# Selective-scan (Mamba) block with conditioned normalisation, followed by linear attention

A Trainium2 kernel in raw Bass, and a series of changes to it. Each change is traced through the code, then its result is given.

Each of the eight batches is cut into sixteen scan units, four channel groups by four groups of states, and every compute engine runs its own unrolled loop over the unit number g. Pool (VectorE for unit 0) multiplies `dtu` by `Br` into one of ten `hs` slots, VectorE scans it against the decays in the two-slot `ring`, and the product with `Cr` is made by VectorE or, for the units that `by_pool` names, by Pool five trips later. TensorE adds the states of a channel group into the PSUM tile `YT` with identity transposes, and VectorE gates the finished group in `gate_y`. Projections, normalisations and the attention of neighbouring batches are hung on fixed slots of the same loops. Only counting semaphores such as `s_y_acc`, `s_scan_done` and `s_ygT_ready` order the engines.

## The inputs

The reference program's inputs, by name, type and shape:

~~~text
x: float32 [8, 256, 256]
cond_2048: float32 [8, 512]
mask_BxSx1_fk1: float32 [8, 256, 1]
L0_cond_ln_g: float32 [256]
L0_cond_ln_b: float32 [256]
L0_cond_ada_w: float32 [768, 512]
L0_cond_ada_b: float32 [768]
L0_cond_in_proj_w: float32 [1024, 256]
L0_cond_conv_w: float32 [512, 4]
L0_cond_conv_b: float32 [512]
L0_cond_x_proj_w: float32 [96, 512]
L0_cond_dt_proj_w: float32 [512, 64]
L0_cond_dt_proj_b: float32 [512]
L0_cond_A_log: float32 [512, 16]
L0_cond_D_param: float32 [512]
L0_cond_out_proj_w: float32 [256, 512]
L1_cond_ln_w: float32 [256]
L1_cond_ln_b: float32 [256]
L1_cond_Wq: float32 [256, 256]
L1_cond_bq: float32 [256]
L1_cond_Wk: float32 [256, 256]
L1_cond_bk: float32 [256]
L1_cond_Wv: float32 [256, 256]
L1_cond_bv: float32 [256]
L1_cond_W_emb: float32 [512, 512]
L1_cond_b_emb: float32 [512]
L1_cond_ln2_w: float32 [256]
L1_cond_ln2_b: float32 [256]
L1_cond_W_out: float32 [256, 256]
L1_cond_b_out: float32 [256]
~~~

## The kernel

This version passes the check below. Parts that the changes do not touch are left out, as marked.

~~~python
from contextlib import ExitStack
import concourse.bass as bass
from concourse import mybir
F32 = mybir.dt.float32
BF16 = mybir.dt.bfloat16
ALU = mybir.AluOpType
ACT = mybir.ActivationFunctionType
AX = mybir.AxisListType
P = 128
NB, T, D, DI, N = 8, 256, 256, 512, 16
RANK, TAPS, HEADS = 64, 4, 8
DH = D // HEADS
KC = 512 // P
KD = D // P
DC = DI // P
TC = T // P
NQ = 4
UPC = N // NQ
U = DC * UPC
NU = NQ * T
EPS = 1e-5
BIG = 1e37
MASKED = 1e6
DBUF, XBUF = 10, 3
BEHIND = 5
THIRDS = (0, 64, 96)
SPLIT = THIRDS[-1] + 1
ONES_ROW = RANK + 2 * N
LAST_B = NB - 1
NROW = (4 * D + NB * T) // P
COLS = {}
_at = 0
for _name, _n in (("A_log", DC * N), ("conv_w", DC * TAPS), ("conv_b", DC), ("D_par", DC), ("ln_g", KD),
                  ("ln_b", KD), ("ada_b", 2 * KD), ("emb_b", 2 * KD), ("ln1_w", KD), ("ln1_b", KD), ("ln2_w", KD),
                  ("ln2_b", KD), ("mask", NB * TC),
                  ("bias_rows", 4 * D // P), ("mask_rows", NB * T // P)):
    COLS[_name] = (_at, _at + _n)
    _at += _n
NPAR = _at
FIRST, LAST = -26, NB * U + 26
def due(g, slot):
    b, at = divmod(g - slot, U)
    return b if at == 0 and 0 <= b < NB else None
def by_pool(g):
    return g % U in (1, 5, 9, 13) and g > 1
def pool_units(g):
    return sum(by_pool(i) for i in range(g))
def dve_units(g):
    return g - pool_units(g)
def summed_after(g):
    return g - 1 if g >= 1 and by_pool(g - 1) else None
def sums_until(g):
    return g + 2 if by_pool(g) else g if g >= 1 and by_pool(g - 1) else g + 1
def due_by(g, slot, by):
    if g == U + slot + by:
        return 1
    b = due(g, slot)
    return None if b == 1 else b
def due_soon(g, slot):
    if g == U + slot - 4:
        return 1
    b = due(g, slot)
    return None if b == 1 else b
def build(nc, a, out):
    ctx = ExitStack()
    with ctx:
        def sb(name, shape):
            return ctx.enter_context(nc.sbuf_tensor(name, shape, F32))
        def sbb(name, shape):
            return ctx.enter_context(nc.sbuf_tensor(name, shape, BF16))
        def ps(name, shape):
            return ctx.enter_context(nc.psum_tensor(name, shape, F32))
        def sem(name):
            return ctx.enter_context(nc.semaphore(name))
# ... lines 75 to 127 left out
        gate_dram = nc.dram_tensor("gate_rows", (NB, D), F32, kind="Internal").ap()
        rows_dram = nc.dram_tensor("rows_split", (3, 4 * D + NB * T), BF16, kind="Internal").ap()
        bc_dram = nc.dram_tensor("bc_rows", (2, 2 * N, T), F32, kind="Internal").ap()
# ... lines 131 to 133 left out
        PX = ps("PX", [P, 2, T])
        PY = ps("PY", [P, 2, T])
        PZ = ps("PZ", [P, 2, T])
# ... lines 137 to 249 left out
        def pcol(name, lo=0, hi=None):
            s, e = COLS[name]
            return par[:, s + lo:(e if hi is None else s + hi)]
        def xz_bank(b, h):
            if b == 0:
                return (PX, PY, PZ, ring[:, 0, 0:2, :])[h]
            return (PX, PY, PX, PY)[h] if b == 1 else PX
        def y_bank(b):
            return ring[:, 0, 0:2, :] if b == LAST_B else PY
        def z_bank(b):
            return ring[:, 0, 2:4, :] if b == LAST_B else PZ
        def v_bank(b):
            return ring[:, 1, 0:2, :] if b == LAST_B else PY
        def k_bank(b):
            return ring[:, 1, 2:4, :] if b == LAST_B else PZ
        def last_half(c):
            return (y_bank(LAST_B), PX)[c][:, 0, :]
        def xT_of(b):
            return xnT if b == LAST_B else xT
        def xh_of(b):
            return xhat if b == LAST_B else xh
        def flat(bank):
            return bank.rearrange("p e t -> p (e t)")
        def over_batches(col):
            return col.unsqueeze(2).to_broadcast([P, col.shape[1], NB])
        block = ctx.enter_context(nc.Block())
        @block.sync
        def _(sp):
            def load_x(b):
                if b >= XBUF:
                    sp.wait_ge(s_x1_ready, b - XBUF + 1)
                sp.dma_start(xg[:, b % XBUF], a["x"][b].rearrange("(c p) d -> p c d", p=P)).then_inc(
                    x_loaded[b % XBUF], 16)
            def broadcast_b(b, q):
                if b >= 1:
                    sp.wait_ge(s_dbu_ready, U * b - UPC + q)
                sp.dma_start(Br[:, NQ * q:NQ * q + NQ],
                             bc_dram[b % 2, NQ * q:NQ * q + NQ].unsqueeze(0).to_broadcast([P, NQ, T])).then_inc(b_loaded[q], 16)
# ... lines 288 to 312 left out
            def load_gate(b):
                if b >= 2:
                    sp.wait_ge(s_gated, b - 1)
                sp.dma_start(gate[:, b % 2, :], gate_dram[b].unsqueeze(0).to_broadcast([P, D])).then_inc(
                    gate_loaded[b % 2], 16)
            def store(b):
                sp.wait_ge(s_fin_ready, b + 1)
                sp.dma_start(out[b].rearrange("(c p) d -> p c d", p=P), fin[:, :, :]).then_inc(s_out_stored, 16)
            def load_seg(tile, src, seg, n, sem):
                sp.dma_start(tile, src[:, seg:seg + n].rearrange("(k p) e -> p k e", p=P)).then_inc(sem, 16)
# ... lines 323 to 340 left out
            for i, w in enumerate(("Wq", "Wk", "Wv", "W_out")):
                sp.dma_start(wqkvo[:, i], a[w].rearrange("(k p) e -> p k e", p=P)).then_inc(s_ld_post, 16)
            sp.dma_start(blockmask[:, :], a["blockmask"]).then_inc(s_ld_post, 16)
            load_x(2)
            sp.wait_ge(s_split_ready, 1)
# ... lines 346 to 348 left out
            sp.wait_ge(s_split_stored, 32)
            sp.wait_ge(s_pool_const, 8)
            for s, p in enumerate(THIRDS):
                sp.dma_start(rows3[p:p + 1, :], rows_dram[s].unsqueeze(0)).then_inc(s_rows_ready, 16)
# ... lines 353 to 370 left out
            sp.wait_ge(s_last_stored, 16 * TC)
        @block.gpsimd
        def _(pool):
            nc.gpsimd.memset(ones3[:, :], 0.0).then_inc(s_pool_const, 1)
            for i, p in enumerate(THIRDS):
                pool.wait_ge(s_pool_const, 1 + i)
                nc.gpsimd.memset(ones3[p:p + 1, :], 1.0).then_inc(s_pool_const, 1)
            pool.wait_ge(s_pool_const, 4)
            nc.gpsimd.memset(mhalf[:, :], -0.5).then_inc(s_pool_const, 1)
            pool.wait_ge(s_pool_const, 5)
            nc.gpsimd.memset(wdt[RANK:ONES_ROW, :], 0.0).then_inc(s_pool_const, 1)
            pool.wait_ge(s_pool_const, 6)
            nc.gpsimd.memset(xdbl[ONES_ROW:ONES_ROW + 1, :], 1.0).then_inc(s_pool_const, 1)
            pool.wait_ge(s_pool_const, 7)
            nc.gpsimd.memset(rows3[:, :], 0.0).then_inc(s_pool_const, 1)
            pool.wait_ge(s_pool_const, 8)
            def rstd(ready, b, mv, ve, rs, nb, ve_sem, rs_sem, nbp_sem):
                pool.wait_ge(ready, 2 * TC * (b + 1))
                nc.gpsimd.tensor_scalar(ve[:, :], mv[:, :, 1], EPS, None, ALU.add).then_inc(ve_sem, 1)
                pool.wait_ge(ve_sem, b + 1)
                nc.gpsimd.tensor_tensor(rs[:, :], ve[:, :], mhalf[:, :], ALU.pow).then_inc(rs_sem, 1)
                pool.wait_ge(rs_sem, 2 * b + 1)
                nc.gpsimd.tensor_tensor(nb[:, :], mv[:, :, 0], rs[:, :], ALU.mult).then_inc(nbp_sem, 1)
                pool.wait_ge(nbp_sem, b + 1)
                nc.gpsimd.tensor_scalar(nb[:, :], nb[:, :], -1.0, None, ALU.mult).then_inc(rs_sem, 1)
            def rstd0(b):
                if b >= 1:
                    pool.wait_ge(s_xhat_ready, TC * b)
                rstd(s_st0_ready, b, mv0, ve0, rs0, nb0, s_ve0_ready, s_rs0_ready, s_nbp0)
            def softplus_sum(b, h):
                pool.wait_ge(s_vln_ready, 2 * b + h + 1)
                half = slice(2 * h, 2 * h + 2)
                nc.gpsimd.tensor_tensor(dt[:, b % 2, half], dt[:, b % 2, half], vln[:, half], ALU.add).then_inc(
                    s_dt_sum, 1)
                pool.wait_ge(s_dt_sum, 2 * b + h + 1)
                nc.gpsimd.tensor_tensor(dtu[:, b % 2, half], dt[:, b % 2, half], u[:, b % 2, half],
                                        ALU.mult).then_inc(s_dtu_ready, 1)
                pool.wait_ge(s_dtu_ready, 2 * b + h + 1)
                nc.gpsimd.memset(dt[:, b % 2, half, 0:1], BIG).then_inc(s_dt_ready, 1)
            def softplus_0(b):
                if b >= 1:
                    softplus_sum(b, 0)
            def softplus_1(b):
                softplus_sum(b, 1)
            def inputs_of(b, i):
# ... lines 416 to 418 left out
                if g == 1:
                    pool.wait_ge(s_dtu_ready, 1)
                    pool.wait_ge(s_dt_ready, 1)
                if g == 5:
                    pool.wait_ge(s_emb_mm, 2)
                if dc == 0:
                    pool.wait_ge(b_loaded[q], 16 * (b + 1))
                if g >= DBUF:
                    pool.wait_ge(s_y_acc, sums_until(g - DBUF))
                nc.gpsimd.tensor_tensor(
                    hs[:, g % DBUF], dtu[:, b % 2, dc, :].unsqueeze(1).to_broadcast([P, NQ, T]),
                    Br[:, NQ * q:NQ * q + NQ, :], ALU.mult).then_inc(s_dbu_ready, 1)
            def states_times_c(b, i):
                g, q = U * b + i, i % UPC
                pool.wait_ge(s_scan_done, g + 1)
                if i < 2 * UPC:
                    pool.wait_ge(c_loaded[q], 16 * (b + 1))
                nc.gpsimd.tensor_tensor(hs[:, g % DBUF], hs[:, g % DBUF], Cr[:, NQ * q:NQ * q + NQ, :],
                                        ALU.mult).then_inc(s_hc_pool, 1)
            def residual(b):
                pool.wait_ge(s_gated, b + 1)
                nc.gpsimd.tensor_tensor(x1[:, b % 2], x1[:, b % 2], xg[:, b % XBUF], ALU.add).then_inc(s_x1_ready, 1)
            def rstd1(b):
                if b >= 1:
                    pool.wait_ge(s_xh_ready, TC * b)
                rstd(s_st1_ready, b, mv1, ve1, rs1, nb1, s_ve1_ready, s_rs1_ready, s_nbp1)
            def rstd2(b):
                if b >= 1:
                    pool.wait_ge(s_yh_ready, TC * b)
                rstd(s_st2_ready, b, mv2, ve2, rs2, nb2, s_ve2_ready, s_rs2_ready, s_nbp2)
            for g in range(FIRST, LAST):
                if 0 <= g < NB * U:
                    inputs_of(g // U, g % U)
                if 0 <= g - BEHIND < NB * U and by_pool(g - BEHIND):
                    states_times_c((g - BEHIND) // U, (g - BEHIND) % U)
                for slot, step in ((-17, rstd0), (-1, softplus_0), (3, softplus_1), (26, residual), (28, rstd1),
                                   (40, rstd2)):
                    b = due(g, slot)
                    if b is not None and not (b == LAST_B and slot > 20) and not (b == LAST_B - 1 and step is rstd2):
                        step(b)
            def last_rstd(c, mv, ve, rs, nb, st_sem, rs_sem):
                pool.wait_ge(st_sem, 4 * c + 4)
                nc.gpsimd.tensor_tensor(rs[:, c:c + 1], ve[:, c:c + 1], mhalf[:, c:c + 1], ALU.pow).then_inc(rs_sem, 1)
                pool.wait_ge(rs_sem, 2 * c + 1)
                nc.gpsimd.tensor_tensor(nb[:, c:c + 1], mv[:, c, 0:1], rs[:, c:c + 1], ALU.mult).then_inc(rs_sem, 1)
            pool.wait_ge(s_xh_ready, TC * LAST_B)
            last_rstd(0, mv1, ve1, rs1, nb1, s_last_st1, s_last_rs1)
            last_rstd(1, mv1, ve1, rs1, nb1, s_last_st1, s_last_rs1)
            rstd2(LAST_B - 1)
            pool.wait_ge(s_yh_ready, TC * LAST_B)
            last_rstd(0, mv2, ve2, rs2, nb2, s_last_st2, s_last_rs2)
            last_rstd(1, mv2, ve2, rs2, nb2, s_last_st2, s_last_rs2)
        @block.scalar
        def _(act):
            def setup():
                act.wait_ge(s_ld_par, 32)
                nc.scalar.activation(cT[:, :, :], cT[:, :, :], ACT.Silu).then_inc(s_sc_ready, 1)
                nc.scalar.activation(Aneg[:, :], pcol("A_log"), ACT.Exp).then_inc(s_aexp_ready, 1)
            def normalize(dst, src, rs, nb, ready, cs=range(TC)):
                for c in cs:
                    nc.scalar.activation(dst[:, c, :], src[:, c, :], ACT.Identity, bias=nb[:, c:c + 1],
                                         scale=rs[:, c:c + 1]).then_inc(ready, 1)
            def normalize0(b):
                act.wait_ge(s_rs0_ready, 2 * b + 2)
                if b >= 1:
                    act.wait_ge(s_xT_mm, b)
                normalize(xhat, xg[:, b % XBUF], rs0, nb0, s_xhat_ready)
            def modulated(b):
# ... lines 487 to 489 left out
                for k in range(KD):
                    nc.scalar.activation(xnT[:, k, :], PX[:, k, :], ACT.Identity, bias=m0b[:, k, b:b + 1],
                                         scale=m0s[:, k, b:b + 1]).then_inc(s_xn_ready, 1)
            def conv_last_tap(b, h):
                act.wait_ge(s_xz_mm, 4 * b + h + 1)
                if b >= 1:
                    act.wait_ge(s_dt_sum, 2 * b - 1 + h)
                for e in range(2):
                    dc = 2 * h + e
                    nc.scalar.activation(conv[:, dc, :], xz_bank(b, h)[:, e, :], ACT.Identity, bias=pcol("conv_b", dc, dc + 1),
                                         scale=pcol("conv_w", TAPS * dc + 3, TAPS * dc + 4)).then_inc(s_conv0_ready, 1)
            def copy_z(b):
                if b == 0:
                    return
                act.wait_ge(s_xz_mm, 4 * b + 3)
                if b >= 2:
                    act.wait_ge(s_ygT_ready, DC * (b - 1))
                nc.scalar.activation(zs[:, b % 2, 0, :], flat(xz_bank(b, 2)), ACT.Copy).then_inc(s_z_ready, 1)
            def silu_z_first(b):
                if b == 0:
                    act.wait_ge(s_xz_mm, 3)
                    nc.scalar.activation(zs[:, 0, 0, :], flat(PZ), ACT.Silu).then_inc(s_z_ready, 2)
                else:
                    act.wait_ge(s_z_ready, 3 * b + 1)
                    nc.scalar.activation(zs[:, b % 2, 0, :], zs[:, b % 2, 0, :], ACT.Silu).then_inc(s_z_ready, 1)
            def silu_z_second(b):
                act.wait_ge(s_xz_mm, 4 * b + 4)
                nc.scalar.activation(zs[:, b % 2, 1, :], flat(xz_bank(b, 3)), ACT.Silu).then_inc(s_z_ready, 1)
            def silu_u(b):
                act.wait_ge(s_tap_done, 3 * DC * (b + 1))
                if b >= 2:
                    act.wait_ge(s_uD_ready, DC * (b - 1))
                nc.scalar.activation(u[:, b % 2], conv[:, :, :], ACT.Silu).then_inc(s_u_ready, 1)
            def copy_xdbl(b):
                act.wait_ge(s_xp_mm, b + 1)
                if b >= 1:
                    act.wait_ge(s_bc_stored, 16 * b)
                nc.scalar.activation(xdbl[0:ONES_ROW, :], PX[0:ONES_ROW, 0, :], ACT.Copy).then_inc(s_xdbl_ready, 1)
# ... lines 528 to 538 left out
            def softplus_log(b, h):
                half = slice(2 * h, 2 * h + 2)
                act.wait_ge(s_vabs_ready, 2 * b + h + 1)
                nc.scalar.activation(vln[:, half], vln[:, half], ACT.Exp, scale=-1.0).then_inc(s_vexp_ready, 1)
                act.wait_ge(s_vexp_ready, 2 * b + h + 1)
                nc.scalar.activation(vln[:, half], vln[:, half], ACT.Ln, bias=1.0).then_inc(s_vln_ready, 1)
            def skip_term(b, dc):
                if DC * b + dc >= 2:
                    act.wait_ge(s_uD_added, DC * b + dc - 1)
                nc.scalar.activation(uD[:, dc % 2, :], u[:, b % 2, dc, :], ACT.Copy,
                                     scale=pcol("D_par", dc, dc + 1)).then_inc(s_uD_ready, 1)
            def decays(b, i):
                g, dc, q = U * b + i, i // UPC, i % UPC
# ... lines 552 to 565 left out
            def copy_yg(b):
                for h, bank in ((0, z_bank(b)), (1, y_bank(b))):
                    act.wait_ge(s_yback_mm, 2 * b + h + 1)
                    if b >= 1:
                        act.wait_ge(s_out_mm, b)
                    nc.scalar.activation(yg[:, 2 * h:2 * h + 2, :], bank[:, :, :], ACT.Copy).then_inc(s_yg_ready, 1)
            def normalize1(b):
                act.wait_ge(s_rs1_ready, 2 * b + 2)
                if b >= 1:
                    act.wait_ge(s_yT_mm, b)
                normalize(xh, x1[:, b % 2], rs1, nb1, s_xh_ready)
            def normalize2(b):
                act.wait_ge(s_rs2_ready, 2 * b + 2)
                act.wait_ge(s_x1T_mm, b + 1)
                normalize(xh, yq, rs2, nb2, s_yh_ready)
            def norm1(b):
# ... lines 582 to 584 left out
                for k in range(KD):
                    nc.scalar.activation(xT_of(b)[:, k, :], z_bank(b)[:, k, :], ACT.Identity, bias=pcol("ln1_b", k, k + 1),
                                         scale=pcol("ln1_w", k, k + 1)).then_inc(s_xT_ready, 1)
            def exp_q(b):
                act.wait_ge(s_qsub_ready, b + 1)
                nc.scalar.activation(qe[:, :, :], qe[:, :, :], ACT.Exp).then_inc(s_qe_ready, 1)
            def exp_k(b):
                act.wait_ge(s_kmax_ready, b + 1)
                for k in range(KD):
                    nc.scalar.activation(ke[:, k, :], k_bank(b)[:, k, :], ACT.Exp, bias=kmax[:, k:k + 1],
                                         accum_out=ksum[:, k:k + 1]).then_inc(s_ke_ready, 1)
            def mask_v(b):
                act.wait_ge(s_v_mm, b + 1)
                for c in range(TC):
                    nc.scalar.activation(vm[:, c, :], v_bank(b)[:, c, :], ACT.Copy,
                                         scale=pcol("mask", TC * b + c, TC * b + c + 1)).then_inc(s_v_ready, 1)
            def copy_qT(b):
                act.wait_ge(s_qT_mm, b + 1)
                nc.scalar.activation(qT[:, :, :], z_bank(b)[:, :, :], ACT.Copy).then_inc(s_qT_ready, 1)
            def copy_kT(b):
                act.wait_ge(s_kT_mm, b + 1)
                nc.scalar.activation(kT[:, :, :], PY[:, :, :], ACT.Copy).then_inc(s_kT_ready, 1)
            def silu_h(b):
                act.wait_ge(s_yT_mm, b + 1)
                act.wait_ge(s_emb_ready, 1 + 3 * KD)
                for k in range(KD):
                    nc.scalar.activation(xT_of(b)[:, k, :], z_bank(b)[:, k, :], ACT.Silu, bias=m1b[:, k, b:b + 1],
                                         scale=m1s[:, k, b:b + 1]).then_inc(s_hT_ready, 1)
            def last_normalize1(c):
                act.wait_ge(s_last_rs1, 2 * c + 2)
                normalize(xhat, x1[:, LAST_B % 2], rs1, nb1, s_xh_ready, (c,))
            def last_normalize2(c):
                act.wait_ge(s_last_rs2, 2 * c + 2)
                act.wait_ge(s_x1T_mm, NB)
                normalize(xhat, yq, rs2, nb2, s_yh_ready, (c,))
            def last_yg(dcs, bank):
                n = len(dcs)
                act.wait_ge(s_last_yback, dcs[-1] + 1)
                act.wait_ge(s_out_mm, LAST_B)
                nc.scalar.activation(yg[:, dcs[0]:dcs[0] + n, :], bank[:, 0:n, :], ACT.Copy).then_inc(s_last_yg, n)
            def last_copy_kT():
                act.wait_ge(s_kT_mm, NB)
                nc.scalar.activation(kT[:, :, :], PX[:, :, :], ACT.Copy).then_inc(s_kT_ready, 1)
            def last_steps():
                copy_qT(LAST_B - 1)
# ... lines 630 to 645 left out
            def conv_last_tap_0(b):
                conv_last_tap(b, 0)
            def conv_last_tap_1(b):
                conv_last_tap(b, 1)
            def softplus_parts_0(b):
                softplus_parts(b, 0)
            def softplus_parts_1(b):
                softplus_parts(b, 1)
# ... lines 654 to 663 left out
                    silu_h(b - 3)
                nc.scalar.preload_act_table_set("natural_log_exp_and_others")
            setup()
            for g in range(FIRST, NB * U):
                if 0 <= g < NB * U:
                    decays(g // U, g % U)
                for dc in range(DC):
                    b = due(g, UPC * dc - 2)
                    if b is not None:
                        skip_term(b, dc)
                if g == LAST_B * U + 14:
                    last_yg((2,), PX)
                for slot, step in ((-17, normalize0), (-16, modulated), (-15, conv_last_tap_0), (-14, conv_last_tap_1),
                                   (-11, copy_z), (-6, copy_xdbl), (-5, softplus_parts_0), (-3, softplus_parts_1),
                                   (19, copy_yg), (25, normalize1), (26, norm1), (30, exp_q), (30, exp_k), (31, mask_v), (32, copy_qT),
                                   (33, copy_kT), (38, normalize2)):
                    late = 1 if step in (conv_last_tap_0, conv_last_tap_1) else 0
                    b = due_soon(g, slot) if step is normalize0 else due_by(g, slot, late)
                    if b is not None:
                        step(b)
                if g == 1:
                    softplus_log(0, 1)
                if g == LAST_B * U + 13:
                    last_yg((0, 1), PX)
                if (g + 9) % U == 0 and 0 <= (g + 9) // U < NB + 3:
                    silus((g + 9) // U)
            last_steps()
        @block.vector
        def _(dve):
            V = nc.vector
            def stats(b, src, st, mv, ready):
                for c in range(TC):
                    V.bn_stats(st[:, c, :], src[:, c, :]).then_inc(ready, 1)
                for c in range(TC):
                    dve.wait_ge(ready, 2 * TC * b + TC)
                    V.bn_aggr(mv[:, c, :], st[:, c, :]).then_inc(ready, 1)
            def stats0(b):
                dve.wait_ge(x_loaded[b % XBUF], 16 * (b // XBUF + 1))
                if b >= 1:
                    dve.wait_ge(s_ve0_ready, b)
                stats(b, xg[:, b % XBUF], st0, mv0, s_st0_ready)
# ... lines 705 to 714 left out
            def first_inputs():
                dve.wait_ge(s_vln_ready, 1)
                V.tensor_tensor(dt[:, 0, 0:2], dt[:, 0, 0:2], vln[:, 0:2], ALU.add).then_inc(s_dt_sum, 1)
                dve.wait_ge(s_dt_sum, 1)
                V.tensor_tensor(dtu[:, 0, 0:2], dt[:, 0, 0:2], u[:, 0, 0:2], ALU.mult).then_inc(s_dtu_ready, 1)
                dve.wait_ge(s_dtu_ready, 1)
                V.memset(dt[:, 0, 0:2, 0:1], BIG).then_inc(s_dt_ready, 1)
                dve.wait_ge(b_loaded[0], 16)
                V.tensor_tensor(hs[:, 0], dtu[:, 0, 0, :].unsqueeze(1).to_broadcast([P, NQ, T]), Br[:, 0:NQ, :],
                                ALU.mult).then_inc(s_dbu_first, 1)
            def scan_unit(b, i):
                g = U * b + i
# ... lines 727 to 733 left out
                decays = ring[:, g % 2].rearrange("p n t -> p (n t)")
                V.tensor_tensor_scan(driven if by_pool(g) else decays, decays, driven, 0.0, ALU.mult, ALU.add).then_inc(
                    s_scan_done, 1)
                if by_pool(g):
                    return
                dve.wait_ge(s_scan_done, g + 1)
                if i < 2 * UPC:
                    dve.wait_ge(c_loaded[q], 16 * (b + 1))
                V.tensor_tensor(hs[:, g % DBUF], ring[:, g % 2], Cr[:, NQ * q:NQ * q + NQ, :], ALU.mult).then_inc(s_hc_dve, 1)
            def gate_y(b, dc):
                dve.wait_ge(s_y_acc, U * b + UPC * (dc + 1))
                dve.wait_ge(s_z_ready, 3 * b + 3)
                if b >= 1:
                    dve.wait_ge(s_yback_mm, 2 * b)
                V.tensor_tensor(ygT[:, :, P * dc:P * dc + P], YT[:, :, :], zs[:, b % 2, :, P * dc:P * dc + P],
                                ALU.mult).then_inc(s_ygT_ready, 1)
            def gate_x(b):
                dve.wait_ge(s_out_mm, b + 1)
# ... lines 752 to 754 left out
                V.tensor_tensor(x1[:, b % 2], PY[:, :, :], gate[:, b % 2, :].unsqueeze(1).to_broadcast([P, TC, D]),
                                ALU.mult).then_inc(s_gated, 1)
            def stats1(b):
                dve.wait_ge(s_x1_ready, b + 1)
                stats(b, x1[:, b % 2], st1, mv1, s_st1_ready)
            def max_qk(b):
                if b < LAST_B:
                    dve.wait_ge(s_q_mm, b + 1)
                heads = y_bank(b)[:, :, :].rearrange("p c (h e) -> p (c h) e", h=HEADS)
                if b == LAST_B:
                    dve.wait_ge(s_k_mm, b + 1)
                    V.tensor_reduce(kmax[:, :], k_bank(b)[:, :, :], AX.X, ALU.max, negate=True).then_inc(s_kmax_ready, 1)
                    dve.wait_ge(s_q_mm, b + 1)
                V.tensor_reduce(qmax[:, :, :].rearrange("p c h -> p (c h)"), heads, AX.X,
                                ALU.max).then_inc(s_qmax_ready, 1)
                if b < LAST_B:
                    dve.wait_ge(s_k_mm, b + 1)
                    V.tensor_reduce(kmax[:, :], PZ[:, :, :], AX.X, ALU.max, negate=True).then_inc(s_kmax_ready, 1)
                if b == LAST_B:
                    dve.wait_ge(s_yh_ready, TC * b)
                dve.wait_ge(s_qmax_ready, b + 1)
                V.tensor_tensor(qe[:, :, :].rearrange("p c (h e) -> p (c h) e", h=HEADS), heads,
                                qmax[:, :, :].rearrange("p c h -> p (c h)").unsqueeze(2).to_broadcast(
                                    [P, TC * HEADS, DH]), ALU.subtract).then_inc(s_qsub_ready, 1)
            def sum_k(b):
                dve.wait_ge(s_ke_ready, KD * (b + 1))
                V.reciprocal(rk[:, :], ksum[:, :]).then_inc(s_krec_ready, 1)
            def head_blocks(b):
                dve.wait_ge(s_att_mm, b + 1)
                dve.wait_ge(s_krec_ready, b + 1)
                for k in range(KD):
                    V.scalar_tensor_tensor(att[:, k, :], k_bank(b)[:, 0, P * k:P * k + P], rk[:, k:k + 1], blockmask[:, :],
                                           ALU.mult, ALU.mult).then_inc(s_att_ready, 1)
                if b == LAST_B:
                    dve.wait_ge(s_last_heads, 1)
                sums_q = v_bank(b)[:, 0, 0:TC * HEADS] if b == LAST_B else PZ[:, 1, 0:TC * HEADS]
                V.reciprocal(rq[:, :, :].rearrange("p c h -> p (c h)"), sums_q).then_inc(s_qrec_ready, 1)
            def normalize_q(b):
                dve.wait_ge(s_y_mm, b + 1)
                dve.wait_ge(s_qrec_ready, b + 1)
                dve.wait_ge(s_qT_mm, b + 1)
                V.tensor_tensor(yq[:, :, :].rearrange("p c (h e) -> p (c h) e", h=HEADS),
                                PY[:, :, :].rearrange("p c (h e) -> p (c h) e", h=HEADS),
                                rq[:, :, :].rearrange("p c h -> p (c h)").unsqueeze(2).to_broadcast(
                                    [P, TC * HEADS, DH]), ALU.mult).then_inc(s_yq_ready, 1)
            def stats2(b):
                dve.wait_ge(s_yq_ready, b + 1)
                stats(b, yq, st2, mv2, s_st2_ready)
            def finish(b):
                dve.wait_ge(s_o_mm, b + 1)
                if b >= 1:
                    dve.wait_ge(s_out_stored, 16 * b)
                V.tensor_tensor(fin[:, :, :], PY[:, :, :], x1[:, b % 2], ALU.add).then_inc(s_fin_ready, 1)
            def setup_rows():
                lo, n = COLS["bias_rows"][0], NROW
                V.tensor_scalar(par[:, lo + 4 * D // P:lo + n], par[:, lo + 4 * D // P:lo + n], -1.0, MASKED, ALU.add,
                                ALU.mult).then_inc(s_split_step, 1)
                dve.wait_ge(s_split_step, 1)
                V.tensor_copy(parts[:, 0, :], par[:, lo:lo + n]).then_inc(s_split_step, 1)
# ... lines 814 to 821 left out
            def setup():
                dve.wait_ge(s_aexp_ready, 1)
                V.tensor_scalar(Aneg[:, :], Aneg[:, :], -1.0, -1e-30, ALU.mult, ALU.min).then_inc(s_aneg_ready, 1)
                setup_rows()
                dve.wait_ge(s_mod_mm, 1)
# ... lines 827 to 829 left out
                for k in range(KD):
                    for dst, w in ((m0s, "ln_g"), (m0b, "ln_b")):
                        V.tensor_scalar(dst[:, k, :], mods[:, KD + k, :], 1.0, pcol(w, k, k + 1), ALU.add,
                                        ALU.mult).then_inc(s_mod_ready, 1)
                dve.wait_ge(s_mod_ready, 1 + 2 * KD)
                for k in range(KD):
                    V.tensor_tensor(m0b[:, k, :], m0b[:, k, :], mods[:, k, :], ALU.add).then_inc(s_m0_ready, 2)
            def setup_gate8():
                dve.wait_ge(s_emb_mm, 2)
                V.tensor_tensor(gate8[:, :], PZ[0:NB, 1, :], gb8[:, :], ALU.add).then_inc(s_gate8_ready, 1)
            def add_emb_bias():
                dve.wait_ge(s_emb_mm, 2)
# ... lines 842 to 852 left out
            def last_moments(c, st, mv, ve, src, st_sem):
# ... lines 854 to 857 left out
                V.tensor_scalar(ve[:, c:c + 1], mv[:, c, 1:2], EPS, None, ALU.add).then_inc(st_sem, 1)
                V.tensor_scalar(mv[:, c, 0:1], mv[:, c, 0:1], -1.0, None, ALU.mult).then_inc(st_sem, 1)
            def last_x1(c):
                b, i = LAST_B, LAST_B % 2
                dve.wait_ge(s_out_mm, LAST_B + c + 1)
                if c == 0:
                    dve.wait_ge(gate_loaded[i], 16 * (b // 2 + 1))
                    dve.wait_ge(s_fin_ready, b - 1)
                    dve.wait_ge(s_xh_ready, TC * LAST_B)
                V.tensor_tensor(x1[:, i, c], last_half(c), gate[:, i, :], ALU.mult).then_inc(s_gated, 1)
                dve.wait_ge(s_gated, LAST_B + c + 1)
                V.tensor_tensor(x1[:, i, c], x1[:, i, c], xg[:, b % XBUF, c], ALU.add).then_inc(s_last_added, 1)
                dve.wait_ge(s_last_added, c + 1)
                last_moments(c, st1, mv1, ve1, x1[:, i], s_last_st1)
            def last_y(c):
                b = LAST_B
                dve.wait_ge(s_y_mm, b + c + 1)
                if c == 0:
                    dve.wait_ge(s_qrec_ready, b + 1)
                    dve.wait_ge(s_qT_mm, b + 1)
                    dve.wait_ge(s_yh_ready, TC * LAST_B)
                V.tensor_tensor(yq[:, c, :].rearrange("p (h e) -> p h e", h=HEADS),
                                last_half(c).rearrange("p (h e) -> p h e", h=HEADS),
                                rq[:, c, :].unsqueeze(2).to_broadcast([P, HEADS, DH]), ALU.mult).then_inc(s_last_added, 1)
                dve.wait_ge(s_last_added, TC + c + 1)
                last_moments(c, st2, mv2, ve2, yq, s_last_st2)
            def last_finish(c):
                i = LAST_B % 2
                dve.wait_ge(s_o_mm, LAST_B + c + 1)
                V.tensor_tensor(x1[:, i, c], last_half(c), x1[:, i, c], ALU.add).then_inc(s_last_out, 1)
# ... lines 888 to 901 left out
                last_finish(1)
            def conv_taps_0(b):
                conv_taps(b, 0)
            def conv_taps_1(b):
                conv_taps(b, 1)
            for g in range(FIRST, NB * U):
                if g == 0:
                    first_inputs()
                if 0 <= g < NB * U:
                    scan_unit(g // U, g % U)
                for dc in range(DC):
                    b = due(g, UPC * (dc + 1))
                    if b is not None:
                        gate_y(b, dc)
                for slot, step in ((-25, stats0), (-16, conv_taps_0), (-14, conv_taps_1), (21, gate_x),
                                   (22, stats1), (27, max_qk), (30, sum_k), (32, head_blocks), (33, normalize_q),
                                   (34, stats2), (40, finish)):
                    b = due_by(g, slot, 2 if step in (conv_taps_0, conv_taps_1) else 0)
                    if b is not None:
                        step(b)
                if g == -21:
                    setup()
                for at, step in ((3, setup_gate8), (8, add_emb_bias)):
                    if g == at:
                        step()
            last_steps()
        @block.tensor
        def _(pe):
            M = nc.tensor.matmul
            def keep_on(n, first=False):
                for i in range(n):
                    M(spare, ones3[:, 0:P], ones3[:, :], start=first and i == 0, stop=False, skip_group_check=True)
            def transposes(dst, src):
                for k in range(2):
                    for c in range(2):
                        ins = nc.tensor.transpose(dst[:, k, P * c:P * c + P], src[:, c, P * k:P * k + P], ident[:, :])
                return ins
# ... lines 939 to 944 left out
            def setup_ada():
                pe.wait_ge(s_pool_const, 4)
                keep_on(40, True)
                pe.wait_ge(s_sc_ready, 1)
                pe.wait_ge(s_ld_ada, 32)
                pm = PX[:, 0, 0:2 * KD * NB].rearrange("p (j b) -> p j b", b=NB)
                setup_mods(pm, adaT, 0).then_inc(s_mod_mm, 1)
                keep_on(4)
# ... lines 953 to 1013 left out
            def dt_proj(b, h):
                if h == 0:
                    pe.wait_ge(s_xdbl_ready, b + 1)
                else:
                    pe.wait_ge(s_vabs_ready, 2 * b + 1)
                for e in range(2):
                    lo = P * (2 * h + e)
                    ins = M(PX[:, e, :], wdt[:, lo:lo + P], xdbl[:, :], start=True, stop=True)
                ins.then_inc(s_dt_mm, 1)
                if b == 0:
                    keep_on(8)
            def sum_states(b, i):
                g, dc, q = U * b + i, i // UPC, i % UPC
                if by_pool(g):
                    pe.wait_ge(s_hc_pool, pool_units(g + 1))
                else:
                    pe.wait_ge(s_hc_dve, dve_units(g + 1))
                if q == 0:
                    pe.wait_ge(s_uD_ready, DC * b + dc + 1)
                    if DC * b + dc >= 1:
                        pe.wait_ge(s_ygT_ready, DC * b + dc)
                    for c in range(TC):
                        ins = M(YT[:, c, :], uD[:, dc % 2, P * c:P * c + P], ident[:, :], is_transpose=True,
                                start=(c == 0), stop=False, skip_group_check=True)
                    ins.then_inc(s_uD_added, 1)
                for j in range(NQ):
                    for c in range(TC):
                        ins = M(YT[:, c, :], hs[:, g % DBUF, j, P * c:P * c + P], ident[:, :], is_transpose=True,
                                start=False, stop=(q == UPC - 1 and j == NQ - 1 and c == TC - 1),
                                skip_group_check=True)
                ins.then_inc(s_y_acc, 1)
# ... lines 1045 to 1072 left out
            def out_part(c, dcs):
                for k in dcs:
                    ins = M(last_half(c), yg[:, k, P * c:P * c + P], wo[:, k, :], start=(k == 0), stop=(k == DC - 1),
                            skip_group_check=True)
                return ins
            def last_early():
                pe.wait_ge(s_last_yg, 3)
                for c in range(TC):
                    out_part(c, (0, 1, 2))
            def out_half(dst, c):
                for k in range(DC):
                    ins = M(dst, yg[:, k, P * c:P * c + P], wo[:, k, :], start=(k == 0), stop=(k == DC - 1))
                return ins
# ... lines 1086 to 1091 left out
            def bias_rows(dst, w):
                M(dst[:, :, :], ones3[:, 0:P], rows3[:, D * w:D * w + D].unsqueeze(1).to_broadcast([SPLIT, TC, D]), start=True,
                  stop=False, skip_group_check=True)
# ... lines 1095 to 1116 left out
            def v_rows(b):
                pe.wait_ge(s_qsub_ready, b + 1)
                rows(PY, 2, b).then_inc(s_v_mm, 1)
# ... lines 1120 to 1159 left out
            def turn_half(dst, src, c):
                for k in range(KD):
                    ins = nc.tensor.transpose(dst[:, k, P * c:P * c + P], src[:, c, P * k:P * k + P], ident[:, :])
                return ins
            def last_steps():
# ... lines 1165 to 1206 left out
                pe.wait_ge(s_yh_ready, TC * b)
                transposes(PZ, xh).then_inc(s_yT_mm, 1)
                pe.wait_ge(s_att_ready, KD * NB)
                for c in range(TC):
                    for h in range(KD):
                        ins = M(last_half(c)[:, P * h:P * h + P], qT[:, h, P * c:P * c + P], att[:, h, :], start=True, stop=True)
                    ins.then_inc(s_y_mm, 1)
                output(b - 1)
                keep_on(4)
# ... lines 1216 to 1228 left out
                            ins.then_inc(s_o_mm, 1)
            def in_proj_0(b):
                in_proj(b, 0)
            def in_proj_1(b):
                in_proj(b, 1)
            def in_proj_2(b):
                in_proj(b, 2)
            def in_proj_3(b):
                in_proj(b, 3)
            def dt_proj_0(b):
                dt_proj(b, 0)
            def dt_proj_1(b):
                dt_proj(b, 1)
            setup_ada()
            for g in range(FIRST, NB * U):
                if 0 <= g < NB * U and not by_pool(g):
                    sum_states(g // U, g % U)
                    if summed_after(g) is not None:
                        sum_states(summed_after(g) // U, summed_after(g) % U)
                if g == LAST_B * U + 12:
                    pe.wait_ge(s_last_yg, 2)
                    last_back((2,), PX, 3)
                for slot, step in ((17, transpose_back), (19, out_proj), (-19, transpose_x), (-18, in_proj_0), (-16, in_proj_1), (-14, in_proj_2),
                                   (-13, in_proj_3), (39, output), (-9, x_proj), (-8, dt_proj_0), (-6, dt_proj_1),
                                   (23, transpose_x1), (24, q_and_k),
                                   (28, v_rows), (29, transpose_qk), (31, k_times_v), (31, q_times_att),
                                   (35, transpose_y)):
                    b = due_by(g, slot, -2 if step is in_proj_1 else 1 if step is in_proj_2 else 2 if step is in_proj_3 else 0)
                    if b is not None and not (b == LAST_B - 1 and step in (k_times_v, q_times_att)):
                        step(b)
                if g == LAST_B * U + 10:
                    pe.wait_ge(s_vabs_ready, 2 * NB)
                    last_back((0, 1), PX, 2)
                if g == LAST_B * U + 14:
                    last_early()
                if g == -2:
                    setup_emb()
            last_steps()
def kernel(x, cond_2048, mask_BxSx1_fk1, L0_cond_ln_g, L0_cond_ln_b, L0_cond_ada_w, L0_cond_ada_b, L0_cond_in_proj_w,
           L0_cond_conv_w, L0_cond_conv_b, L0_cond_x_proj_w, L0_cond_dt_proj_w, L0_cond_dt_proj_b, L0_cond_A_log,
           L0_cond_D_param, L0_cond_out_proj_w, L1_cond_ln_w, L1_cond_ln_b, L1_cond_Wq, L1_cond_bq, L1_cond_Wk,
# ... lines 1270 to 1274 left out
    def cols(v):
        v = np.asarray(v)
        v = v.reshape(v.shape[0] // P, P, -1)
        return v.transpose(1, 0, 2).reshape(P, -1)
# ... lines 1279 to 1295 left out
    aps = {k: nc.dram_tensor(f"in_{k}", v.shape, mybir.dt.from_np(v.dtype), kind="ExternalInput").ap()
           for k, v in arrays.items()}
    out = nc.dram_tensor("out", (NB, T, D), F32, kind="ExternalOutput").ap()
# ... lines 1299 to 1302 left out
~~~

## The check

Each version is built for the chip and then run in the instruction-level simulator with its race detector on. The run must end, and the outputs must be finite and agree with the reference within bounds. A version can fail by a data race (a PSUM bank conflict among them), a semaphore race, a deadlock, NaN or inf, wrong values, a read of memory that it has not written, or a refusal by the build. The simulator fills memory that was never written with NaN and refuses most reads of bytes that still belong to an earlier tile.

## Change 1, to the kernel above

This one passes the check and is taken as given; some later changes start from it.

~~~diff
--- before.py
+++ after.py
@@ -47,10 +47,12 @@
     return sum(by_pool(i) for i in range(g))
 def dve_units(g):
     return g - pool_units(g)
+def deferred(g):
+    return by_pool(g) and g % UPC != UPC - 1
 def summed_after(g):
-    return g - 1 if g >= 1 and by_pool(g - 1) else None
+    return g - 1 if g >= 1 and deferred(g - 1) else None
 def sums_until(g):
-    return g + 2 if by_pool(g) else g if g >= 1 and by_pool(g - 1) else g + 1
+    return g + 2 if deferred(g) else g if g >= 1 and deferred(g - 1) else g + 1
 def due_by(g, slot, by):
     if g == U + slot + by:
         return 1
@@ -1241,7 +1243,7 @@
                 dt_proj(b, 1)
             setup_ada()
             for g in range(FIRST, NB * U):
-                if 0 <= g < NB * U and not by_pool(g):
+                if 0 <= g < NB * U and not deferred(g):
                     sum_states(g // U, g % U)
                     if summed_after(g) is not None:
                         sum_states(summed_after(g) // U, summed_after(g) % U)
~~~

## Change 2, on top of change 1

~~~diff
--- before.py
+++ after.py
@@ -42,7 +42,7 @@
     b, at = divmod(g - slot, U)
     return b if at == 0 and 0 <= b < NB else None
 def by_pool(g):
-    return g % U in (1, 5, 9, 13) and g > 1
+    return g % U in (1, 4, 7, 10, 13) and g > 4
 def pool_units(g):
     return sum(by_pool(i) for i in range(g))
 def dve_units(g):
@@ -1243,7 +1243,7 @@
                 dt_proj(b, 1)
             setup_ada()
             for g in range(FIRST, NB * U):
-                if 0 <= g < NB * U and not deferred(g):
+                if 0 <= g < NB * U and not by_pool(g):
                     sum_states(g // U, g % U)
                     if summed_after(g) is not None:
                         sum_states(summed_after(g) // U, summed_after(g) % U)
~~~

The change moves the Pool units to 1, 4, 7, 10 and 13 of each batch, from unit 7 onward, and makes the TensorE loop skip every by_pool unit, while summed_after keeps testing deferred. Two things are to be checked: whether sum_states is issued once for every unit, so that s_y_acc reaches each awaited count, and whether each group's q == 0 sum enters YT before its other sums.

With `g > 4` the first Pool units are 7, 10 and 13. Trip 7 of the TensorE loop is skipped because `by_pool(7)` is true. Trip 8 asks `summed_after(8)`, which tests `deferred(7)`; 7 % UPC is 3, equal to `UPC - 1`, so the answer is None. No trip sums unit 7, and units 0 to 6 leave `s_y_acc` at 7.

Trip 8 begins with the sum of unit 8, with dc = 2 and q = 0. Its wait for `s_hc_dve` at 8 is met by the products of units 0 to 6 and 8, but `s_ygT_ready` must reach 2. The second increment belongs to `gate_y(0, 1)`, which VectorE meets in its own trip 8 and which waits for `s_y_acc` at 8. The eighth increment can come only from TensorE's sum of unit 8. Each waits for the other, and whatever counts scans or VectorE products stops behind them.

The second place is faulty too: unit 20 has q = 0 and is deferred, so trip 21 would sum unit 21 ahead of the group's `start`. That lies in batch 1, which is never reached.

Verdict: it deadlocks.

Result: the version deadlocked.

~~~text
DeadlockException: Deadlock detected!
simulate(): machine quiescent with 53 timeline(s) still parked — deadlock:
  core 0 I-1119: parked on SemWait { wait: SyncWait { sync_type: semaphore, id: 149, ant_name: Some("hc_dve"), wait_mode: sem_ge_imm, wait_value: Some(9), wait_reg: None }, receive_overhead_ns: 8 }
  core 0 I-111: parked on SemWait { wait: SyncWait { sync_type: semaphore, id: 149, ant_name: Some("hc_dve"), wait_mode: sem_ge_imm, wait_value: Some(11), wait_reg: None }, receive_overhead_ns: 0 }
  core 0 I-1120: parked on DeviceAcquire { device: Engine { engine: Activation, component: WAIT_STAGE }, role: OTHER, parts: DeviceParts { mask: 65535, mode: 0 } }
  core 0 I-1121: parked on DeviceAcquire { device: Engine { engine: Activation, component: WAIT_STAGE }, role: OTHER, parts: DeviceParts { mask: 65535, mode: 0 } }
[cut]
~~~

## Change 3, to the kernel above

~~~diff
--- before.py
+++ after.py
@@ -42,7 +42,7 @@
     b, at = divmod(g - slot, U)
     return b if at == 0 and 0 <= b < NB else None
 def by_pool(g):
-    return g % U in (1, 5, 9, 13) and g > 1
+    return g % U in (1, 5, 9, 11, 13) and g > 1
 def pool_units(g):
     return sum(by_pool(i) for i in range(g))
 def dve_units(g):
~~~

The change adds unit 11 of each batch to the units whose product with Cr is computed by Pool. Two things are to be checked: whether Pool's read of Cr for q == 3 is ordered after the load counted by c_loaded[3], and whether sum_states of units 11 and 12 run in an order that satisfies the waits on s_y_acc and s_ygT_ready and keeps YT's groups apart.

At unit 11, i is 11 and `if i < 2 * UPC` is false, so Pool issues no wait on `c_loaded[3]`. VectorE waits for `c_loaded[3]` at units 3 and 7, neither of them a Pool unit, and scans unit 11 later in the same in-order stream. Pool's wait for `s_scan_done` at 12 includes that scan, so its read of `Cr` follows the load. The first place holds.

TensorE skips trip 11. Before trip 12 it has summed units 0 to 10, with 9 after 10, so `s_y_acc` is 11. Trip 12 issues `sum_states` for unit 12 first and for unit 11 second. Unit 12 has dc = 3 and q = 0 and waits for `s_ygT_ready` at 3. That increment is `gate_y(0, 2)`, in VectorE's trip 12, which waits for `s_y_acc` at 12. On TensorE the twelfth sum is unit 12's own, and unit 11's is queued behind it.

The circle is closed: unit 12 waits for the gate, and the gate for a twelfth sum, which can only be unit 12's while unit 11 stands behind it. VectorE never scans unit 13, so Pool's product for it stops as well. The order would also put unit 11 into `YT` after the next group's `start`, but the wait stands in front of that write.

Verdict: it deadlocks.

Result: the version deadlocked.

~~~text
DeadlockException: Deadlock detected!
simulate(): machine quiescent with 45 timeline(s) still parked — deadlock:
  core 0 I-113: parked on SemWait { wait: SyncWait { sync_type: semaphore, id: 150, ant_name: Some("hc_pool"), wait_mode: sem_ge_imm, wait_value: Some(4), wait_reg: None }, receive_overhead_ns: 0 }
  core 0 I-1152: parked on SemWait { wait: SyncWait { sync_type: semaphore, id: 148, ant_name: Some("scan_done"), wait_mode: sem_ge_imm, wait_value: Some(14), wait_reg: None }, receive_overhead_ns: 8 }
  core 0 I-1153: parked on DeviceAcquire { device: Engine { engine: Activation, component: WAIT_STAGE }, role: OTHER, parts: DeviceParts { mask: 65535, mode: 0 } }
  core 0 I-1154: parked on DeviceAcquire { device: Engine { engine: Activation, component: WAIT_STAGE }, role: OTHER, parts: DeviceParts { mask: 65535, mode: 0 } }
[cut]
~~~

## Change 4, on top of change 1

~~~diff
--- before.py
+++ after.py
@@ -42,7 +42,7 @@
     b, at = divmod(g - slot, U)
     return b if at == 0 and 0 <= b < NB else None
 def by_pool(g):
-    return g % U in (1, 5, 9, 13) and g > 1
+    return g % U in (1, 4, 7, 10, 13) and g > 4
 def pool_units(g):
     return sum(by_pool(i) for i in range(g))
 def dve_units(g):
~~~

The change moves the Pool units to 1, 4, 7, 10 and 13 of each batch from unit 7 onward, with deferred still choosing which sums TensorE postpones. Two things are to be checked: whether TensorE's wait for s_hc_pool at unit 7 can be met without Pool waiting on that sum, and whether each group's q == 0 sum, with its start flag and s_ygT_ready wait, precedes the group's other sums into YT.

Unit 7 is a Pool unit, and 7 % UPC is 3, so it is not deferred: trip 7 of TensorE waits for `s_hc_pool` at `pool_units(8)`, which is 1. Pool makes that product in trip 12, behind `inputs_of` for units 10, 11 and 12, whose `s_y_acc` waits are 1, 2 and 3. TensorE has made seven sums by then, and VectorE scans unit 7 before its gate in trip 8. The first place holds.

Unit 20 has 20 % U = 4 and 20 % UPC = 0, so it is deferred although q = 0. Trip 21 sums unit 21 first: q is 1, so `start=False`, and its states are added to what the previous group left in `YT`. Unit 20 follows and opens the group with `start=(c == 0)`. In the Trainium skill, "PSUM — Partial Sum Buffer" states that such a matmul clears the written bits of the whole bank, and later writes overwrite where a bit is clear. `uD` replaces the contents, and unit 21's sum is gone.

`s_y_acc` still reaches 24, so `gate_y(1, 1)` proceeds. In batches 1 to 7, channels 128 to 255 lack states 4 to 7: finite, wrong output.

Verdict: it gives wrong values.

Result: the version gave wrong values.

~~~text
output 0 (8, 256, 256): relative error 5.267e-02 (under 2e-2 is asked for); farthest at (3, 23, 94): -0.4852234125137329 for 2.2519710063934326
~~~

## Change 5, on top of change 1

~~~diff
--- before.py
+++ after.py
@@ -42,7 +42,7 @@
     b, at = divmod(g - slot, U)
     return b if at == 0 and 0 <= b < NB else None
 def by_pool(g):
-    return g % U in (1, 5, 9, 13) and g > 1
+    return g % U in (1, 5, 9, 11, 13) and g > 1
 def pool_units(g):
     return sum(by_pool(i) for i in range(g))
 def dve_units(g):
~~~

The change adds unit 11 of each batch to the Pool units, and deferred leaves its sum at its own turn in the TensorE loop. Two things are to be checked: whether Pool reaches states_times_c for unit 11 while TensorE waits on s_hc_pool and VectorE on s_y_acc, and whether Pool's read of Cr for q == 3 is ordered after the load counted by c_loaded[3].

Unit 11 has 11 % UPC = 3, so `deferred(11)` is false and TensorE sums it in trip 11, waiting for `s_hc_pool` at `pool_units(12)` = 3. Sums 0 to 10 are done, so `s_y_acc` is 11. VectorE scans units 11 and 12 before `gate_y(0, 2)` waits for 12. Pool makes the product in trip 16. Up to there its `inputs_of` waits ask at most `sums_until(5)` = 7 of `s_y_acc`, and `states_times_c` asks 12 of `s_scan_done`, both reached. For `softplus_0(1)` in Pool's trip 15, TensorE issues `dt_proj` in trips 8 and 10, ahead of unit 11. `s_hc_pool` reaches 3, unit 11's sum makes 12, and the gate opens before unit 12 needs it.

For unit 11, i is not below `2 * UPC`, so Pool has no `c_loaded[3]` wait. VectorE has it: units 3 and 7 wait for `c_loaded[3]` at `16 * (b + 1)` before their products. The scan of unit 11 comes after these in a queue that is strict FIFO, and Pool waits for that scan through `s_scan_done`. The load is complete when Pool reads `Cr`.

Verdict: it passes the check.

Result: the version passed the check.

## Change 6, to the kernel above

~~~diff
--- before.py
+++ after.py
@@ -384,6 +384,8 @@
             pool.wait_ge(s_pool_const, 7)
             nc.gpsimd.memset(rows3[:, :], 0.0).then_inc(s_pool_const, 1)
             pool.wait_ge(s_pool_const, 8)
+            nc.gpsimd.memset(att[:, :, :], 0.0).then_inc(s_pool_const, 1)
+            pool.wait_ge(s_pool_const, 8)
             def rstd(ready, b, mv, ve, rs, nb, ve_sem, rs_sem, nbp_sem):
                 pool.wait_ge(ready, 2 * TC * (b + 1))
                 nc.gpsimd.tensor_scalar(ve[:, :], mv[:, :, 1], EPS, None, ALU.add).then_inc(ve_sem, 1)
@@ -452,7 +454,7 @@
                 if 0 <= g - BEHIND < NB * U and by_pool(g - BEHIND):
                     states_times_c((g - BEHIND) // U, (g - BEHIND) % U)
                 for slot, step in ((-17, rstd0), (-1, softplus_0), (3, softplus_1), (26, residual), (28, rstd1),
-                                   (40, rstd2)):
+                                   (41, rstd2)):
                     b = due(g, slot)
                     if b is not None and not (b == LAST_B and slot > 20) and not (b == LAST_B - 1 and step is rstd2):
                         step(b)
~~~

The change adds a Pool memset of att to zero that raises s_pool_const to 9, followed by a wait for 8, and moves rstd2 from slot 40 to 41. Two things are to be checked: whether the memset of att is ordered before VectorE's first write in head_blocks, and whether rstd2 at slot 41 still supplies s_rs2_ready without a circular wait through normalize2.

The memset of `att` is the ninth increment of `s_pool_const`; the wait for 8 behind it is already met and orders nothing. VectorE first writes `att` in `head_blocks(0)`, trip 32. In trip 22 `stats1(0)` has waited for `s_x1_ready` at 1, raised by Pool's `residual(0)` in trip 26 of its stream, after the memset. In the Trainium skill, "GPSIMD Engine Reference" states that a core takes the next instruction once its share of the last is finished and that an instruction completes when all eight cores have reported. So `s_x1_ready` at 1 implies the whole memset. `head_blocks` then overwrites all 128 columns for both k.

At slot 41, `rstd2(b)` stands behind one more step, `inputs_of` for unit 16b + 41, which waits for `s_y_acc` at `sums_until(16b + 31)` = 16b + 32; unit 16b + 36 is no Pool unit. `rstd2(b)` needs `stats2(b)` from VectorE's trip 16b + 34 in any case, and in trip 16b + 32 `gate_y(b + 1, 3)` has waited for that same 16b + 32. The new position adds no dependency, so `normalize2(b)`, parked at trip 16b + 38, receives `s_rs2_ready`.

Verdict: it passes the check.

Result: the version passed the check.
